# A change to a kernel

A Trainium2 kernel in raw Bass. Each change is traced through the code before it is run; then its result is given, and at the end why.

## The inputs

From the reference program:

~~~python
kernel_name = 'mk_early_fusion_d1_tok_img768_r4_32d4cd'
~~~

The reference program's inputs, by name, type and shape:

~~~text
x: float32 [8, 3, 64, 64]
txt: float32 [8, 128, 192]
L0_tok_W0: float32 [64, 48]
L0_tok_b0: float32 [64]
L0_tok_W1: float32 [64, 192]
L0_tok_b1: float32 [64]
L0_tok_W2: float32 [64, 768]
L0_tok_b2: float32 [64]
L0_tok_Wf: float32 [192, 192]
L0_tok_bf: float32 [192]
L0_tok_idx0: int32 [4096]
L0_tok_idx1: int32 [1024]
L0_tok_idx2: int32 [256]
L0_attn_w_qkv: float32 [12, 3, 192, 64]
L0_attn_w_o: float32 [768, 192]
L0_ffn_Wr: float32 [8, 192]
L0_ffn_Wi: float32 [8, 768, 192]
L0_ffn_bi: float32 [8, 768]
L0_ffn_Wo: float32 [8, 192, 768]
L0_ffn_bo: float32 [8, 192]
~~~

## The kernel

This version passes the check below. Parts that the changes do not touch are left out, as marked.

~~~python
from contextlib import ExitStack
import numpy as np
import concourse.bass as bass
from concourse import mybir
F32 = mybir.dt.float32
F32R = mybir.dt.float32r
I32 = mybir.dt.int32
U32 = mybir.dt.uint32
ALU = mybir.AluOpType
ACT = mybir.ActivationFunctionType
AX_X = mybir.AxisListType.X
P = 128
B = 8
IMG, CH, GP = 64, 3, 16
TOK_IMG = IMG * IMG // GP
TOK_TXT = 128
SEQ = TOK_IMG + TOK_TXT
D = 192
KH = D // 2
MT = SEQ // P
NT = B * MT
NTOK = NT * P
HEADS, DH = 12, 64
NPAIR = HEADS // 2
DI = HEADS * DH
EMB = 64
E = 8
F = 768
FT = F // P
FH = F // 2
NBLK = 2 * NT + E
NBLK_LOADED = NBLK + 4
ROW = D + 2
EPS = 1e-5
PRIMED = 1
class FillCount:
    AHEAD = 5
    PER_BATCH = (12, 11)
    def __init__(self, engine, free):
        self.engine, self.free, self.n = engine, free, [0, 0]
        self.ahead = 0
    def enter_loop(self):
        assert self.n == [self.AHEAD] * 2
        self.ahead, self.n = self.AHEAD, [0, 0]
    def done(self, j, b):
        return b * self.PER_BATCH[j] * (self.ahead > 0) + self.ahead + self.n[j]
    def next(self, j, b):
        self.engine.wait_ge(self.free[j], self.done(j, b) + PRIMED)
        self.n[j] += 1
        return j
    def settled(self, b):
        for j in range(2):
            self.engine.wait_ge(self.free[j], self.done(j, b) + PRIMED)
def fused_layer_kernel(nc, xp0, xp1, xp2, txt, W0T, b0, W1T, b1, W2T, b2, WfT, bf, idx0, idx1, idx2,
                       wqkv, wo, WrT, WiT, bi, WoT, bo, base2, ident_c, tri_c, A1, A2, expert_of, keep,
                       block_no, dest_c, xg_init, xg, z, out):
    ctx = ExitStack()
    def sb(stack, name, shape, dt=F32):
        return stack.enter_context(nc.sbuf_tensor(name, shape, dt))
    def sem(name):
        return ctx.enter_context(nc.semaphore(name))
    with ctx:
        h = sb(ctx, "h", [P, NT + MT, D])
        wi = sb(ctx, "wi", [KH + 1, 2, E * F])
        wo2 = sb(ctx, "wo2", [P, E * FT, D])
        ident = sb(ctx, "ident", [P, P])
        tri = sb(ctx, "tri", [P, P])
        ones = sb(ctx, "ones", [P, P])
# ... lines 69 to 102 left out
        wq = [sb(at, f"wq{s}", [KH, 2, 3 * DI], F32R) for s in range(2)]
        wot = sb(at, "wot", [P, NPAIR, D])
        xnb = sb(at, "xnb", [P, MT, D])
        xb = [sb(at, f"xb{s}", [KH, 2, SEQ], F32R) for s in range(2)]
        v = sb(at, "v", [P, MT, DI])
        qT = [[sb(at, f"qT{i}{s}", [P, SEQ], F32R) for s in range(2)] for i in range(2)]
        kz = [[[sb(at, f"kz{i}{j}{s}", [P, SEQ], F32R) for s in range(2)] for j in range(2)] for i in range(2)]
        pr = [sb(at, f"pr{i}", [P, MT, SEQ]) for i in range(2)]
        pT = sb(at, "pT", [P, MT, SEQ])
        nmax = sb(at, "nmax", [P, 2, MT])
# ... lines 113 to 153 left out
        bank = [ctx.enter_context(nc.psum_tensor(f"bank{i}", [P, 512], F32)) for i in range(8)]
# ... lines 155 to 163 left out
        x_full = [sem("projection0_ready"), sem("projection1_ready")]
        x_hi = [sem("projection0_high_part_ready"), sem("projection1_high_part_ready")]
        w_split, w_high = sem("attention_weights_split"), sem("attention_weights_high_parts")
        x_free = [sem("projection0_copied"), sem("projection1_copied")]
        s_full, s_max, exp_done = sem("scores_ready"), sem("max_ready"), [sem(f"exp_done{m}") for m in range(MT)]
        r_ready, p_ready, p_free = sem("sum_inverted"), sem("probs_ready"), [sem("probs0_used"), sem("probs1_used")]
        t_full, t_free = sem("probs_transposed"), [sem("transpose0_copied"), sem("transpose1_copied")]
# ... lines 171 to 191 left out
        def staged(kt, part):
            if kt == 0:
                return oT[0:KH, 2 * part:2 * part + 2, :].rearrange("p a b -> p (a b)")
            return v[0:KH, part, :]
        @block.sync
        def _(sp):
# ... lines 198 to 219 left out
            for kt in range(2):
                for part in range(3):
                    sp.dma_start(staged(kt, part), wqkv[:, kt, part * DI:(part + 1) * DI]).then_inc(s_attw, 16)
            sp.dma_start(wot[:], wo).then_inc(s_attw, 16)
            sp.wait_ge(h_done, B * MT)
# ... lines 225 to 255 left out
        def _(pool):
# ... lines 257 to 274 left out
            for i in range(2):
                for s in range(2):
                    pool.memset(kz[i][0][s][DH:P, :].bitcast(F32), 0.0).then_inc(s_setup, 1)
                    pool.memset(kz[i][1][s][0:DH, :].bitcast(F32), 0.0).then_inc(s_setup, 1)
            pool.wait_ge(h_done, B * MT)
            for u in range(2):
# ... lines 281 to 283 left out
            pool.wait_ge(r_ln, 6)
            pool.wait_ge(r_copy, 6 + PRIMED)
            for c in range(2):
                for t in range(NT):
                    pool.indirect_dma_start(out=xg, out_offset=bass.IndirectOffsetOnAxis(ap=sloti[:, c, t:t + 1], axis=0),
                                            in_=xn[c][:, t, :], in_offset=None).then_inc(s_scat, 16)
            with pool.Fori(0, NBLK // 2) as i:
                for u in range(2):
                    pool.wait_ge(b_yw, 2 * i + u + 1)
                    pool.nop(nofuse=True)
                    pool.indirect_dma_start(out=z, out_offset=bass.IndirectOffsetOnAxis(ap=dst[u][:, 0:1].bitcast(I32), axis=0),
                                            in_=yv[u][:], in_offset=None).then_inc(b_scat[u], 16)
                    pool.wait_ge(b_scat[u], 16 * (i + 1))
                    pool.sem_inc(y_free[u], 1)
        @block.tensor
        def _(pe):
# ... lines 300 to 303 left out
            def start_product(first):
                if first >= 4:
                    pe.wait_ge(t_ev, first - 3)
# ... lines 307 to 340 left out
            for b in range(0, B, 2):
                start_product(k)
                pe.matmul(bank[k % 4][0:EMB, :], w0[:], g0t[:, b * TOK_IMG:(b + 2) * TOK_IMG],
                          start=True, stop=True).then_inc(t_pe, 1)
                k += 1
            for b in range(0, B, 2):
                start_product(k)
                for j in range(2):
                    last = pe.matmul(bank[k % 4][EMB:P, j * TOK_IMG:(j + 1) * TOK_IMG],
                                     e1[:, (b + j) * 64:(b + j + 1) * 64], a1[:], start=True, stop=True)
                last.then_inc(t_pe, 1)
                k += 1
            for b in range(0, B, 2):
                start_product(k)
                for j in range(2):
                    last = pe.matmul(bank[k % 4][0:EMB, j * TOK_IMG:(j + 1) * TOK_IMG],
                                     e2[:], a2[:, b + j, :], start=True, stop=True)
                last.then_inc(t_pe, 1)
                k += 1
            pe.wait_ge(t_ev, 22)
            for b in range(B):
                for a in range(2):
                    start_product(k)
                    c0 = b * TOK_IMG + a * P
                    pe.matmul(bank[k % 4][:, 0:D], ya[:, c0:c0 + P], wfa[:], start=True, stop=False)
                    pe.matmul(bank[k % 4][:, 0:D], yb[:, c0:c0 + P], wfb[:], start=False, stop=True).then_inc(t_pe, 1)
                    k += 1
            PB = [bank[0], bank[1]]
            SB = bank[2:5]
            TB = bank[5:7]
            OB = bank[7]
            pe.wait_ge(s_attw, 16 * 7)
            pe.wait_ge(w_split, 6)
            pe.wait_ge(s_setup, 11)
            PARTS = ((0, 0), (0, 1), (1, 0))
            fills = FillCount(pe, x_free)
            def split_product(o, lhsT, rhs, kts):
                steps_ = [(kt, a, c) for kt in range(kts) for a, c in PARTS]
                for i, (kt, a, c) in enumerate(steps_):
                    last = pe.matmul(o, lhsT(kt, a), rhs(kt, c), start=i == 0, stop=i == len(steps_) - 1)
                return last
            def transpose_tokens(b, nth):
                pe.wait_ge(a_xn, nth + 1)
                for kt in range(2):
                    o = PB[fills.next(kt, b)]
                    for m in range(MT):
                        last = pe.transpose(o[0:KH, m * P:(m + 1) * P], xnb[:, m, kt * KH:(kt + 1) * KH], ident[:])
                    last.then_inc(x_full[kt], 1)
            def values(b):
                fills.settled(b)
                for m in range(MT):
                    for j in range(2):
                        o = PB[fills.next(j, b)]
                        c0 = 2 * DI + j * 384
                        split_product(o[:, 0:384], lambda kt, a: xb[a][:, kt, m * P:(m + 1) * P],
                                      lambda kt, c: wq[c][:, kt, c0:c0 + 384], 2).then_inc(x_full[j], 1)
            def project(b, p):
                for j in range(2):
                    o = PB[fills.next(j, b)]
                    c0 = j * DI + p * P
                    split_product(o[:, 0:SEQ], lambda kt, a: wq[a][:, kt, c0:c0 + P],
                                  lambda kt, c: xb[c][:, kt, :], 2).then_inc(x_full[j], 1)
            def score(b, n):
                p = n // 2
                if n % 2 == 0:
                    fills.settled(b)
                for m in range(MT):
                    pe.wait_ge(exp_done[m], b * HEADS + n + PRIMED)
                    split_product(SB[m][:, 0:SEQ], lambda kt, a: qT[p % 2][a][:, m * P:(m + 1) * P],
                                  lambda kt, c: kz[p % 2][n % 2][c][:], 1).then_inc(s_full, 1)
            transpose_tokens(0, 0)
            values(0)
            project(0, 0)
            score(0, 0)
            fills.enter_loop()
            with pe.Fori(0, B) as b:
                for n in range(HEADS):
                    p = n // 2
                    if n % 2 == 0 and p + 1 < NPAIR:
                        project(b, p + 1)
                    if n + 1 < HEADS:
                        score(b, n + 1)
                    if n == HEADS - 2:
                        transpose_tokens(b, b + 1)
                    pe.wait_ge(p_ready, b * HEADS + n + 1)
                    for j in range(MT):
                        e = n * MT + j
                        pe.wait_ge(t_free[e % 2], b * (HEADS * MT // 2) + e // 2 + PRIMED)
                        for m in range(MT):
                            last = pe.transpose(TB[e % 2][:, m * P:(m + 1) * P], pr[n % 2][:, m, j * P:(j + 1) * P], ident[:])
                        last.then_inc(t_full, 1)
                    if n % 2 == 0:
                        pe.wait_ge(o_free, b * NPAIR + p + PRIMED)
                    for j in range(MT):
                        e = n * MT + j
                        pe.wait_ge(t_free[e % 2], b * (HEADS * MT // 2) + e // 2 + 1 + PRIMED)
                        last = pe.matmul(OB[(n % 2) * DH:(n % 2) * DH + DH, 0:SEQ], v[:, j, n * DH:(n + 1) * DH],
                                         pT[:, j, :], start=j == 0, stop=j == MT - 1)
                        if j == 0:
                            last.then_inc(p_free[n % 2], 1)
                    if n % 2 == 1:
                        last.then_inc(o_full, 1)
                values(b)
                project(b, 0)
                score(b, HEADS)
                pe.wait_ge(o_free, b * NPAIR + NPAIR + PRIMED)
                for m in range(MT):
                    o = PB[fills.next(m % 2, b)]
                    for p in range(NPAIR):
                        last = pe.matmul(o[:, 0:D], oT[:, p, m * P:(m + 1) * P], wot[:, p, :], start=p == 0, stop=p == NPAIR - 1)
                    last.then_inc(x_full[m % 2], 1)
            pe.wait_ge(h_done, B * MT)
            with pe.Fori(0, NT // 4) as g:
                pe.wait_ge(r_ln, g + 1)
                pe.wait_ge(r_Tev, 2 * g + PRIMED)
                for kt in range(2):
                    for j in range(4):
                        last = pe.transpose(bank[kt][0:KH, j * P:(j + 1) * P], st[:, j, kt * KH:(kt + 1) * KH], ident[:])
                    last.then_inc(r_T, 1)
                pe.wait_ge(r_Tev, 2 * g + 2 + PRIMED)
                pe.wait_ge(r_logev, g + PRIMED)
                for j in range(4):
                    for kt in range(2):
# ... lines 464 to 466 left out
            pe.wait_ge(r_m, 1)
            pe.matmul(bank[0][:, 0:E * NT], tri[:], msum[:], start=True, stop=True)
            pe.matmul(bank[1][:, 0:E * NT], ones[:], msum[:], start=True, stop=True).then_inc(r_cnt, 1)
            HB, TT, YB, XB = bank[0:2], bank[2:4], bank[4:6], bank[6]
            def block_transpose(n, u):
                pe.wait_ge(b_load[u], 16 * ((n - u) // 2 + 1) if isinstance(n, int) else 8 * (n - u) + 16)
                pe.wait_ge(b_xev, n + PRIMED)
                for kt in range(2):
                    last = pe.transpose(XB[0:KH, kt * P:(kt + 1) * P], xr[u][:, kt * KH:(kt + 1) * KH], ident[:])
                last.then_inc(b_x, 1)
            def hidden(n, u, expert):
                pe.wait_ge(b_xev, n + 1 + PRIMED)
                for f in range(2):
                    cols = bass.ds(expert * F + f * FH, FH)
                    pe.matmul(HB[f][:, 0:FH], xT[u][0:KH, 0, :], wi[0:KH, 0, cols], start=True, stop=False)
                    pe.matmul(HB[f][:, 0:FH], xT[u][:, 1, :], wi[:, 1, cols], start=False, stop=True).then_inc(b_h, 1)
            def expert_of_block(n):
                return pe.value_load(bex[0:1, bass.ds(n, 1)], min_val=0, max_val=E - 1)
            pe.wait_ge(s_moew, 64)
            pe.wait_ge(s_setup, 13)
# ... lines 487 to 490 left out
            with pe.Fori(0, NBLK // 2) as i:
                ex = [expert_of_block(2 * i + u) for u in range(3)]
                for u in range(2):
                    n = 2 * i + u
                    for f in range(2):
                        pe.wait_ge(b_g, 2 * n + f + 1)
                        pe.wait_ge(b_tev, 2 * n + PRIMED)
                        for j in range(3):
                            last = pe.transpose(TT[f][:, j * P:(j + 1) * P], hs[:, (3 * f + j) * P:(3 * f + j + 1) * P], ident[:])
                        last.then_inc(b_t, 1)
                    block_transpose(n + 2, u)
                    hidden(n + 1, 1 - u, ex[u + 1])
                    pe.wait_ge(b_yev, n + PRIMED)
                    for j in range(FT):
                        if j % 3 == 0:
                            pe.wait_ge(b_tev, 2 * n + j // 3 + 1 + PRIMED)
                        last = pe.matmul(YB[u][:, 0:D], hT[:, j, :], wo2[:, bass.ds(ex[u] * FT + j, 1), :].rearrange("p o d -> p (o d)"),
                                         start=j == 0, stop=j == FT - 1)
                    last.then_inc(b_y, 1)
        @block.scalar
        def _(act):
            def tok_copy(k, out_, in_, bias=None):
                act.wait_ge(t_pe, k + 1)
                act.wait_ge(t_ev, k)
                if bias is None:
                    act.activation(out_, in_, ACT.Copy).then_inc(t_ev, 1)
                else:
                    act.activation(out_, in_, ACT.Identity, bias=bias).then_inc(t_ev, 1)
# ... lines 519 to 545 left out
            for kt in range(2):
                for part in range(3):
                    if kt == part == 0:
                        act.wait_ge(s_attw, 16 * 7)
                    act.activation(wq[0][:, kt, part * DI:(part + 1) * DI], staged(kt, part), ACT.Copy).then_inc(w_high, 1)
            seen = FillCount(act, None)
            def full(j, b):
                act.wait_ge(x_full[j], seen.done(j, b) + 1)
                seen.n[j] += 1
            def tokens(b):
                for kt in range(2):
                    full(kt, b)
                    act.activation(xb[0][:, kt, :], bank[kt][0:KH, 0:SEQ], ACT.Copy).then_inc(x_hi[kt], 1)
            def values(b):
                for m in range(MT):
                    full(0, b)
                    act.activation(v[:, m, 0:384], bank[0][:, 0:384], ACT.Copy).then_inc(x_free[0], 1)
                    seen.n[1] += 1
            def projected(b, p):
                full(0, b)
                act.activation(qT[p % 2][0][:], bank[0][:, 0:SEQ], ACT.Copy, scale=DH ** -0.5).then_inc(x_hi[0], 1)
                full(1, b)
                act.activation(kz[p % 2][0][0][0:DH, :], bank[1][0:DH, 0:SEQ], ACT.Copy)
                act.activation(kz[p % 2][1][0][DH:P, :], bank[1][DH:P, 0:SEQ], ACT.Copy).then_inc(x_hi[1], 1)
            def exps(b, n):
                act.wait_ge(p_free[n % 2], b * (HEADS // 2) + n // 2 + PRIMED)
                for m in range(MT):
                    act.wait_ge(s_max, b * HEADS * MT + n * MT + m + 1)
                    act.activation(pr[n % 2][:, m, :], bank[2 + m][:, 0:SEQ], ACT.Exp, bias=nmax[:, n % 2, m:m + 1],
                                   accum_out=rsum[:, n % 2, m:m + 1]).then_inc(exp_done[m], 1)
            tokens(0)
            act.wait_ge(w_split, 6)
            values(0)
            projected(0, 0)
            exps(0, 0)
            seen.enter_loop()
            with act.Fori(0, B) as b:
                for n in range(HEADS):
                    if n % 2 == 0 and n // 2 + 1 < NPAIR:
                        projected(b, n // 2 + 1)
                    if n + 1 < HEADS:
                        exps(b, n + 1)
                    if n == HEADS - 2:
                        tokens(b)
                    e = n * MT + 1
                    act.wait_ge(t_full, b * HEADS * MT + e + 1)
                    act.activation(pT[:, 1, :], bank[5 + e % 2][:, 0:SEQ], ACT.Copy).then_inc(t_free[e % 2], 1)
                values(b)
                projected(b, 0)
                exps(b, HEADS)
            act.wait_ge(ln_var, 2)
            act.activation(rstd[:], mv[:, :, 1], ACT.Sqrt, bias=epsc[:]).then_inc(ln_std, 1)
            with act.Fori(0, NT // 4) as g:
                act.wait_ge(r_T, 2 * g + 1 + PRIMED)
                act.activation(xt[:, 0, :], bank[0][0:KH, :], ACT.Copy).then_inc(r_Tev, 1)
                act.wait_ge(r_ln, g + 1)
                for c in range(2):
                    last = act.activation(xn[c][:, bass.ds(g * 4, 4), 0:D], st[:], ACT.Copy)
                last.then_inc(r_copy, 1)
            act.wait_ge(r_d, 1)
# ... lines 606 to 615 left out
        def _(dve):
# ... lines 617 to 630 left out
            dve.engine_nop().then_inc(t_h, 16)
            def layer_stats(done):
                for t in range(NT + MT):
                    last = dve.bn_stats(stats[:, t, :], h[:, t, :])
                last.then_inc(ln_chain, 1)
                dve.wait_ge(ln_chain, done)
                for t in range(NT + MT):
                    last = dve.bn_aggr(mv[:, t, :], stats[:, t, :])
                last.then_inc(ln_var, 1)
                dve.wait_ge(ln_var, done)
            dve.wait_ge(s_txt, 16 * B)
            layer_stats(1)
# ... lines 643 to 645 left out
            for kt in range(2):
                for part in range(3):
                    dve.wait_ge(w_high, kt * 3 + part + 1)
                    cols = slice(part * DI, (part + 1) * DI)
                    dve.tensor_tensor(wq[1][:, kt, cols], staged(kt, part), wq[0][:, kt, cols].bitcast(F32), ALU.subtract).then_inc(w_split, 1)
            seen = FillCount(dve, None)
            def high(j, b, per, ahead):
                dve.wait_ge(x_hi[j], highs[j] + (2 if seen.ahead else 0) + b * 7 * (seen.ahead > 0) + 1)
                highs[j] += 1
                seen.n[j] += 1
            highs = [0, 0]
            def full(j, b):
                dve.wait_ge(x_full[j], seen.done(j, b) + 1)
                seen.n[j] += 1
            def normalised(nth):
                for m in range(MT):
                    t = nth * MT + m
                    last = dve.tensor_scalar(xnb[:, m, :], h_flat[:, bass.ds(t * D, D)], mv[:, bass.ds(t, 1), 0:1].rearrange("p o d -> p (o d)"),
                                             rstd[:, bass.ds(t, 1)], ALU.subtract, ALU.mult)
                last.then_inc(a_xn, 1)
            def tokens(b):
                for kt in range(2):
                    high(kt, b, 7, 2)
                    dve.tensor_tensor(xb[1][:, kt, :], bank[kt][0:KH, 0:SEQ], xb[0][:, kt, :].bitcast(F32), ALU.subtract).then_inc(x_free[kt], 1)
            def values(b):
                for m in range(MT):
                    full(1, b)
                    dve.tensor_copy(v[:, m, 384:768], bank[1][:, 0:384]).then_inc(x_free[1], 1)
                    seen.n[0] += 1
            def projected(b, p):
                high(0, b, 7, 2)
                dve.scalar_tensor_tensor(out=qT[p % 2][1][:], in0=bank[0][:, 0:SEQ], scalar=DH ** -0.5, in1=qT[p % 2][0][:].bitcast(F32),
                                         op0=ALU.mult, op1=ALU.subtract).then_inc(x_free[0], 1)
                high(1, b, 7, 2)
                for j, rows in ((0, slice(0, DH)), (1, slice(DH, P))):
                    last = dve.tensor_tensor(kz[p % 2][j][1][rows, :], bank[1][rows, 0:SEQ], kz[p % 2][j][0][rows, :].bitcast(F32), ALU.subtract)
                last.then_inc(x_free[1], 1)
            def maxes(b, n):
                for m in range(MT):
                    dve.wait_ge(s_full, b * HEADS * MT + n * MT + m + 1)
                    dve.tensor_reduce(nmax[:, n % 2, m:m + 1], bank[2 + m][:, 0:SEQ], AX_X, ALU.max, negate=True).then_inc(s_max, 1)
            def normalise(b, n):
                for m in range(MT):
                    dve.wait_ge(exp_done[m], b * HEADS + n + 1 + PRIMED)
                dve.reciprocal(rinv[:, n % 2, :], rsum[:, n % 2, :]).then_inc(r_ready, 1)
                dve.wait_ge(r_ready, b * HEADS + n + 1)
                for m in range(MT):
                    last = dve.tensor_scalar(pr[n % 2][:, m, :], pr[n % 2][:, m, :], rinv[:, n % 2, m:m + 1], None, ALU.mult)
                last.then_inc(p_ready, 1)
            normalised(0)
            tokens(0)
            values(0)
            projected(0, 0)
            maxes(0, 0)
            normalise(0, 0)
            seen.enter_loop()
            highs[:] = [0, 0]
            with dve.Fori(0, B) as b:
                for n in range(HEADS):
                    p = n // 2
                    if n % 2 == 0 and p + 1 < NPAIR:
                        projected(b, p + 1)
                    if n + 1 < HEADS:
                        maxes(b, n + 1)
                    if n == HEADS - 3:
                        normalised(b + 1)
                    if n == HEADS - 2:
                        tokens(b)
                    for j in (0, 2):
                        e = n * MT + j
                        dve.wait_ge(t_full, b * HEADS * MT + e + 1)
                        dve.tensor_copy(pT[:, j, :], bank[5 + e % 2][:, 0:SEQ]).then_inc(t_free[e % 2], 1)
                    if n + 1 < HEADS:
                        normalise(b, n + 1)
                    if n % 2 == 1:
                        dve.wait_ge(o_full, b * NPAIR + p + 1)
                        dve.tensor_copy(oT[:, p, :], bank[7][:, 0:SEQ]).then_inc(o_free, 1)
                values(b)
                projected(b, 0)
                maxes(b, HEADS)
                for m in range(MT):
                    full(m % 2, b)
                    t = b * MT + m
                    dst_ = h_flat[:, bass.ds(t * D, D)]
                    dve.tensor_tensor(dst_, dst_, bank[m % 2][:, 0:D], ALU.add).then_inc(x_free[m % 2], 1)
                normalise(b, HEADS)
                assert seen.n == list(FillCount.PER_BATCH)
            for j in range(2):
                dve.wait_ge(x_free[j], FillCount.AHEAD + B * FillCount.PER_BATCH[j] + PRIMED)
            dve.wait_ge(p_ready, B * HEADS + 1)
            dve.engine_nop().then_inc(h_done, B * MT)
            layer_stats(2)
# ... lines 738 to 740 left out
            with dve.Fori(0, NT // 4) as g:
                dve.wait_ge(r_T, 2 * g + PRIMED)
                dve.wait_ge(r_copy, g + PRIMED)
                for j in range(4):
                    t = g * 4 + j
                    last = dve.tensor_scalar(st[:, j, :], h_flat[:, bass.ds(t * D, D)], mv[:, bass.ds(t, 1), 0:1].rearrange("p o d -> p (o d)"),
                                             rstd[:, bass.ds(t, 1)], ALU.subtract, ALU.mult)
                last.then_inc(r_ln, 1)
                dve.wait_ge(r_T, 2 * g + 2 + PRIMED)
                dve.tensor_copy(xt[:, 1, :], bank[1][0:KH, :]).then_inc(r_Tev, 1)
                dve.wait_ge(r_log, g + 1)
                dve.tensor_copy(logits[:, bass.ds(g * 4, 4), :].rearrange("p t e -> p (t e)"), bank[2][:, 0:4 * E]).then_inc(r_logev, 1)
            dve.wait_ge(r_logev, NT // 4 + PRIMED)
            steps = [0]
            def step(instruction):
                steps[0] += 1
                instruction.then_inc(r_chain, 1)
                dve.wait_ge(r_chain, steps[0])
            for t in range(NT):
                last = dve.max(mx8[:, t, :], logits[:, t, :])
            step(last)
            for t in range(NT):
                last = dve.max_index(ix8[:, t, :], mx8[:, t, :], logits[:, t, :])
            step(last)
            dve.tensor_tensor(wts[:, 0, :], mx8[:, :, 1], mx8[:, :, 0], ALU.subtract).then_inc(r_d, 1)
            dve.wait_ge(s_attw, 16 * 11)
            for c in range(2):
# ... lines 768 to 804 left out
            def block_copy(u, it):
                dve.wait_ge(b_x, 2 * it + u + 1)
                dve.tensor_copy(xT[u][0:KH, :, :], bank[6][0:KH, 0:2 * P].rearrange("p (k n) -> p k n", k=2)).then_inc(b_xev, 1)
            def address_copy(u, it):
                dve.wait_ge(b_load[u], 16 * (it + 1))
                dve.tensor_copy(dst_next[u][:].bitcast(I32), xr[u][:, D:ROW].bitcast(I32)).then_inc(b_addr, 1)
# ... lines 811 to 814 left out
            with dve.Fori(0, NBLK // 2) as i:
                ex = [dve.value_load(bex[0:1, bass.ds(2 * i + u, 1)], min_val=0, max_val=E - 1) for u in range(2)]
                for u in range(2):
# ... lines 818 to 820 left out
                    block_copy(u, i + 1)
                    dve.wait_ge(y_free[u], i + PRIMED)
                    dve.wait_ge(b_addr, 2 * i + u + 1)
                    dve.tensor_copy(dst[u][:].bitcast(I32), dst_next[u][:].bitcast(I32)).then_inc(b_dst, 1)
                    dve.wait_ge(b_y, 2 * i + u + 1)
                    dve.tensor_tensor(yv[u][:], bank[4 + u][:, 0:D], bo_bc[:, bass.ds(ex[u] * D, D)], ALU.add).then_inc(b_yev, 1)
                    dve.wait_ge(b_yev, 2 * i + u + 1 + PRIMED)
                    dve.wait_ge(b_dst, 2 * i + u + 1)
                    dve.tensor_scalar(yv[u][:], yv[u][:], dst[u][:, 1:2], None, ALU.mult).then_inc(b_yw, 1)
                    address_copy(u, i + 1)
            for b in range(B):
# ... lines 832 to 836 left out
def interpolation(n_in, n_out):
    pos = (np.arange(n_out, dtype=np.float32) + np.float32(0.5)) * np.float32(n_in / n_out) - np.float32(0.5)
    pos = np.clip(pos, 0.0, n_in - 1).astype(np.float32)
    lo = np.floor(pos).astype(np.int64)
    hi = np.minimum(lo + 1, n_in - 1)
    w = (pos - lo).astype(np.float32)
    m = np.zeros((n_in, n_out), np.float32)
    m[lo, np.arange(n_out)] += np.float32(1.0) - w
    m[hi, np.arange(n_out)] += w
    return m
# ... lines 847 to 867 left out
def kernel(x, txt, L0_tok_W0, L0_tok_b0, L0_tok_W1, L0_tok_b1, L0_tok_W2, L0_tok_b2, L0_tok_Wf, L0_tok_bf,
# ... lines 869 to 873 left out
    def patches(p):
        n = IMG // p
        return x.reshape(B, CH, n, p, n, p).transpose(2, 4, 0, 3, 5, 1)
    def halves(w):
        return w.reshape(2, KH, -1).transpose(1, 0, 2)
# ... lines 879 to 900 left out
    for name, value in arrays.items():
        value = np.ascontiguousarray(value)
        given["in_" + name] = value
        aps[name] = nc.dram_tensor("in_" + name, value.shape, mybir.dt.from_np(value.dtype), kind="ExternalInput").ap()
    aps["xg"] = nc.dram_tensor("routed_rows", (NBLK_LOADED * P, ROW), F32, kind="Internal").ap()
    aps["z"] = nc.dram_tensor("routed_results", (2 * NTOK + NBLK_LOADED * P, D), F32, kind="Internal").ap()
    aps["out"] = nc.dram_tensor("out_0", (B, SEQ, D), F32, kind="ExternalOutput").ap()
# ... lines 908 to 911 left out
~~~

## The check

Each version is built for the chip and then run in the instruction-level simulator with its race detector on. The run must end, and the outputs must be finite and agree with the reference within bounds. A version can fail by a data race, a semaphore race, a deadlock, NaN or inf, wrong values, a read of memory that it has not written, or a refusal by the build. The simulator fills memory that was never written with NaN and refuses most reads of bytes that still belong to an earlier tile.

## Change 1, to the kernel above

~~~diff
--- before.py
+++ after.py
@@ -34,16 +34,18 @@
 EPS = 1e-5
 PRIMED = 1
 class FillCount:
-    AHEAD = 5
-    PER_BATCH = (12, 11)
-    def __init__(self, engine, free):
+    def __init__(self, engine, free, ahead, per_batch):
         self.engine, self.free, self.n = engine, free, [0, 0]
-        self.ahead = 0
+        self.ahead, self.per_batch, self.in_loop = ahead, per_batch, False
     def enter_loop(self):
-        assert self.n == [self.AHEAD] * 2
-        self.ahead, self.n = self.AHEAD, [0, 0]
+        assert self.n == list(self.ahead)
+        self.in_loop, self.n = True, [0, 0]
+    def leave_loop(self):
+        assert self.n == list(self.per_batch)
     def done(self, j, b):
-        return b * self.PER_BATCH[j] * (self.ahead > 0) + self.ahead + self.n[j]
+        if not self.in_loop:
+            return self.n[j]
+        return b * self.per_batch[j] + self.ahead[j] + self.n[j]
     def next(self, j, b):
         self.engine.wait_ge(self.free[j], self.done(j, b) + PRIMED)
         self.n[j] += 1
@@ -51,6 +53,8 @@
     def settled(self, b):
         for j in range(2):
             self.engine.wait_ge(self.free[j], self.done(j, b) + PRIMED)
+FILLS = ((6, 5), (12, 11))
+SPLIT_FILLS = ((3, 2), (7, 7))
 def fused_layer_kernel(nc, xp0, xp1, xp2, txt, W0T, b0, W1T, b1, W2T, b2, WfT, bf, idx0, idx1, idx2,
                        wqkv, wo, WrT, WiT, bi, WoT, bo, base2, ident_c, tri_c, A1, A2, expert_of, keep,
                        block_no, dest_c, xg_init, xg, z, out):
@@ -373,7 +377,7 @@
             pe.wait_ge(w_split, 6)
             pe.wait_ge(s_setup, 11)
             PARTS = ((0, 0), (0, 1), (1, 0))
-            fills = FillCount(pe, x_free)
+            fills = FillCount(pe, x_free, *FILLS)
             def split_product(o, lhsT, rhs, kts):
                 steps_ = [(kt, a, c) for kt in range(kts) for a, c in PARTS]
                 for i, (kt, a, c) in enumerate(steps_):
@@ -386,49 +390,64 @@
                     for m in range(MT):
                         last = pe.transpose(o[0:KH, m * P:(m + 1) * P], xnb[:, m, kt * KH:(kt + 1) * KH], ident[:])
                     last.then_inc(x_full[kt], 1)
-            def values(b):
-                fills.settled(b)
-                for m in range(MT):
-                    for j in range(2):
-                        o = PB[fills.next(j, b)]
-                        c0 = 2 * DI + j * 384
-                        split_product(o[:, 0:384], lambda kt, a: xb[a][:, kt, m * P:(m + 1) * P],
-                                      lambda kt, c: wq[c][:, kt, c0:c0 + 384], 2).then_inc(x_full[j], 1)
-            def project(b, p):
+            def values(b, m, j):
+                o = PB[fills.next(j, b)]
+                c0 = 2 * DI + j * 384
+                split_product(o[:, 0:384], lambda kt, a: xb[a][:, kt, m * P:(m + 1) * P],
+                              lambda kt, c: wq[c][:, kt, c0:c0 + 384], 2).then_inc(x_full[j], 1)
+            def project(b, p, j):
+                o = PB[fills.next(j, b)]
+                c0 = j * DI + p * P
+                split_product(o[:, 0:SEQ], lambda kt, a: wq[a][:, kt, c0:c0 + P],
+                              lambda kt, c: xb[c][:, kt, :], 2).then_inc(x_full[j], 1)
+            def score(b, n, m):
+                p = n // 2
+                pe.wait_ge(exp_done[m], b * HEADS + n + PRIMED)
+                split_product(SB[m][:, 0:SEQ], lambda kt, a: qT[p % 2][a][:, m * P:(m + 1) * P],
+                              lambda kt, c: kz[p % 2][n % 2][c][:], 1).then_inc(s_full, 1)
+            def transpose_probs(b, n, j):
+                e = n * MT + j
+                pe.wait_ge(t_free[e % 2], b * (HEADS * MT // 2) + e // 2 + PRIMED)
+                for m in range(MT):
+                    last = pe.transpose(TB[e % 2][:, m * P:(m + 1) * P], pr[n % 2][:, m, j * P:(j + 1) * P], ident[:])
+                last.then_inc(t_full, 1)
+            def fill(b, n):
+                if n % 2 == 1 and n <= 7:
+                    project(b, (n + 1) // 2 + 1, 0)
+                elif n % 2 == 0 and n <= 8:
+                    project(b, n // 2 + 1, 1)
+                if n == 8:
+                    transpose_tokens(b, b + 1)
+                elif n == 9:
+                    fills.settled(b)
+                    project(b, 0, 0)
+                    project(b, 0, 1)
+                elif n == 10:
+                    values(b, 0, 0)
+            transpose_tokens(0, 0)
+            fills.settled(0)
+            for m in range(MT):
                 for j in range(2):
-                    o = PB[fills.next(j, b)]
-                    c0 = j * DI + p * P
-                    split_product(o[:, 0:SEQ], lambda kt, a: wq[a][:, kt, c0:c0 + P],
-                                  lambda kt, c: xb[c][:, kt, :], 2).then_inc(x_full[j], 1)
-            def score(b, n):
-                p = n // 2
-                if n % 2 == 0:
-                    fills.settled(b)
-                for m in range(MT):
-                    pe.wait_ge(exp_done[m], b * HEADS + n + PRIMED)
-                    split_product(SB[m][:, 0:SEQ], lambda kt, a: qT[p % 2][a][:, m * P:(m + 1) * P],
-                                  lambda kt, c: kz[p % 2][n % 2][c][:], 1).then_inc(s_full, 1)
-            transpose_tokens(0, 0)
-            values(0)
-            project(0, 0)
-            score(0, 0)
+                    values(0, m, j)
+            project(0, 0, 0)
+            project(0, 0, 1)
+            project(0, 1, 0)
+            fills.settled(0)
+            for m in range(MT):
+                score(0, 0, m)
             fills.enter_loop()
             with pe.Fori(0, B) as b:
                 for n in range(HEADS):
                     p = n // 2
-                    if n % 2 == 0 and p + 1 < NPAIR:
-                        project(b, p + 1)
-                    if n + 1 < HEADS:
-                        score(b, n + 1)
-                    if n == HEADS - 2:
-                        transpose_tokens(b, b + 1)
                     pe.wait_ge(p_ready, b * HEADS + n + 1)
-                    for j in range(MT):
-                        e = n * MT + j
-                        pe.wait_ge(t_free[e % 2], b * (HEADS * MT // 2) + e // 2 + PRIMED)
-                        for m in range(MT):
-                            last = pe.transpose(TB[e % 2][:, m * P:(m + 1) * P], pr[n % 2][:, m, j * P:(j + 1) * P], ident[:])
-                        last.then_inc(t_full, 1)
+                    transpose_probs(b, n, 0)
+                    transpose_probs(b, n, 1)
+                    if n % 2 == 1:
+                        fills.settled(b)
+                    score(b, n + 1, 0)
+                    transpose_probs(b, n, 2)
+                    score(b, n + 1, 1)
+                    score(b, n + 1, 2)
                     if n % 2 == 0:
                         pe.wait_ge(o_free, b * NPAIR + p + PRIMED)
                     for j in range(MT):
@@ -440,15 +459,19 @@
                             last.then_inc(p_free[n % 2], 1)
                     if n % 2 == 1:
                         last.then_inc(o_full, 1)
-                values(b)
-                project(b, 0)
-                score(b, HEADS)
+                    fill(b, n)
+                for m in range(MT):
+                    for j in range(2):
+                        if (m, j) != (0, 0):
+                            values(b, m, j)
                 pe.wait_ge(o_free, b * NPAIR + NPAIR + PRIMED)
                 for m in range(MT):
                     o = PB[fills.next(m % 2, b)]
                     for p in range(NPAIR):
                         last = pe.matmul(o[:, 0:D], oT[:, p, m * P:(m + 1) * P], wot[:, p, :], start=p == 0, stop=p == NPAIR - 1)
                     last.then_inc(x_full[m % 2], 1)
+                project(b, 1, 0)
+                fills.leave_loop()
             pe.wait_ge(h_done, B * MT)
             with pe.Fori(0, NT // 4) as g:
                 pe.wait_ge(r_ln, g + 1)
@@ -548,7 +571,7 @@
                     if kt == part == 0:
                         act.wait_ge(s_attw, 16 * 7)
                     act.activation(wq[0][:, kt, part * DI:(part + 1) * DI], staged(kt, part), ACT.Copy).then_inc(w_high, 1)
-            seen = FillCount(act, None)
+            seen = FillCount(act, None, *FILLS)
             def full(j, b):
                 act.wait_ge(x_full[j], seen.done(j, b) + 1)
                 seen.n[j] += 1
@@ -556,17 +579,31 @@
                 for kt in range(2):
                     full(kt, b)
                     act.activation(xb[0][:, kt, :], bank[kt][0:KH, 0:SEQ], ACT.Copy).then_inc(x_hi[kt], 1)
-            def values(b):
-                for m in range(MT):
+            def values(b, m, j):
+                if j == 0:
                     full(0, b)
                     act.activation(v[:, m, 0:384], bank[0][:, 0:384], ACT.Copy).then_inc(x_free[0], 1)
+                else:
                     seen.n[1] += 1
-            def projected(b, p):
-                full(0, b)
-                act.activation(qT[p % 2][0][:], bank[0][:, 0:SEQ], ACT.Copy, scale=DH ** -0.5).then_inc(x_hi[0], 1)
-                full(1, b)
-                act.activation(kz[p % 2][0][0][0:DH, :], bank[1][0:DH, 0:SEQ], ACT.Copy)
-                act.activation(kz[p % 2][1][0][DH:P, :], bank[1][DH:P, 0:SEQ], ACT.Copy).then_inc(x_hi[1], 1)
+            def projected(b, p, j):
+                full(j, b)
+                if j == 0:
+                    act.activation(qT[p % 2][0][:], bank[0][:, 0:SEQ], ACT.Copy, scale=DH ** -0.5).then_inc(x_hi[0], 1)
+                else:
+                    act.activation(kz[p % 2][0][0][0:DH, :], bank[1][0:DH, 0:SEQ], ACT.Copy)
+                    act.activation(kz[p % 2][1][0][DH:P, :], bank[1][DH:P, 0:SEQ], ACT.Copy).then_inc(x_hi[1], 1)
+            def fill_copied(b, n):
+                if n % 2 == 1 and n <= 7:
+                    projected(b, (n + 1) // 2 + 1, 0)
+                elif n % 2 == 0 and n <= 8:
+                    projected(b, n // 2 + 1, 1)
+                if n == 8:
+                    tokens(b)
+                elif n == 9:
+                    projected(b, 0, 0)
+                    projected(b, 0, 1)
+                elif n == 10:
+                    values(b, 0, 0)
             def exps(b, n):
                 act.wait_ge(p_free[n % 2], b * (HEADS // 2) + n // 2 + PRIMED)
                 for m in range(MT):
@@ -575,24 +612,30 @@
                                    accum_out=rsum[:, n % 2, m:m + 1]).then_inc(exp_done[m], 1)
             tokens(0)
             act.wait_ge(w_split, 6)
-            values(0)
-            projected(0, 0)
+            for m in range(MT):
+                for j in range(2):
+                    values(0, m, j)
+            projected(0, 0, 0)
+            projected(0, 0, 1)
+            projected(0, 1, 0)
             exps(0, 0)
             seen.enter_loop()
             with act.Fori(0, B) as b:
                 for n in range(HEADS):
-                    if n % 2 == 0 and n // 2 + 1 < NPAIR:
-                        projected(b, n // 2 + 1)
-                    if n + 1 < HEADS:
-                        exps(b, n + 1)
-                    if n == HEADS - 2:
-                        tokens(b)
+                    if n > 0:
+                        fill_copied(b, n - 1)
                     e = n * MT + 1
                     act.wait_ge(t_full, b * HEADS * MT + e + 1)
                     act.activation(pT[:, 1, :], bank[5 + e % 2][:, 0:SEQ], ACT.Copy).then_inc(t_free[e % 2], 1)
-                values(b)
-                projected(b, 0)
-                exps(b, HEADS)
+                    exps(b, n + 1)
+                for m in range(MT):
+                    for j in range(2):
+                        if (m, j) != (0, 0):
+                            values(b, m, j)
+                for m in range(MT):
+                    seen.n[m % 2] += 1
+                projected(b, 1, 0)
+                seen.leave_loop()
             act.wait_ge(ln_var, 2)
             act.activation(rstd[:], mv[:, :, 1], ACT.Sqrt, bias=epsc[:]).then_inc(ln_std, 1)
             with act.Fori(0, NT // 4) as g:
@@ -648,12 +691,12 @@
                     dve.wait_ge(w_high, kt * 3 + part + 1)
                     cols = slice(part * DI, (part + 1) * DI)
                     dve.tensor_tensor(wq[1][:, kt, cols], staged(kt, part), wq[0][:, kt, cols].bitcast(F32), ALU.subtract).then_inc(w_split, 1)
-            seen = FillCount(dve, None)
-            def high(j, b, per, ahead):
-                dve.wait_ge(x_hi[j], highs[j] + (2 if seen.ahead else 0) + b * 7 * (seen.ahead > 0) + 1)
-                highs[j] += 1
+            seen = FillCount(dve, None, *FILLS)
+            highs = FillCount(dve, None, *SPLIT_FILLS)
+            def high(j, b):
+                dve.wait_ge(x_hi[j], highs.done(j, b) + 1)
+                highs.n[j] += 1
                 seen.n[j] += 1
-            highs = [0, 0]
             def full(j, b):
                 dve.wait_ge(x_full[j], seen.done(j, b) + 1)
                 seen.n[j] += 1
@@ -665,25 +708,42 @@
                 last.then_inc(a_xn, 1)
             def tokens(b):
                 for kt in range(2):
-                    high(kt, b, 7, 2)
+                    high(kt, b)
                     dve.tensor_tensor(xb[1][:, kt, :], bank[kt][0:KH, 0:SEQ], xb[0][:, kt, :].bitcast(F32), ALU.subtract).then_inc(x_free[kt], 1)
-            def values(b):
-                for m in range(MT):
+            def values(b, m, j):
+                if j == 1:
                     full(1, b)
                     dve.tensor_copy(v[:, m, 384:768], bank[1][:, 0:384]).then_inc(x_free[1], 1)
+                else:
                     seen.n[0] += 1
-            def projected(b, p):
-                high(0, b, 7, 2)
-                dve.scalar_tensor_tensor(out=qT[p % 2][1][:], in0=bank[0][:, 0:SEQ], scalar=DH ** -0.5, in1=qT[p % 2][0][:].bitcast(F32),
-                                         op0=ALU.mult, op1=ALU.subtract).then_inc(x_free[0], 1)
-                high(1, b, 7, 2)
-                for j, rows in ((0, slice(0, DH)), (1, slice(DH, P))):
-                    last = dve.tensor_tensor(kz[p % 2][j][1][rows, :], bank[1][rows, 0:SEQ], kz[p % 2][j][0][rows, :].bitcast(F32), ALU.subtract)
-                last.then_inc(x_free[1], 1)
-            def maxes(b, n):
-                for m in range(MT):
-                    dve.wait_ge(s_full, b * HEADS * MT + n * MT + m + 1)
-                    dve.tensor_reduce(nmax[:, n % 2, m:m + 1], bank[2 + m][:, 0:SEQ], AX_X, ALU.max, negate=True).then_inc(s_max, 1)
+            def projected(b, p, j):
+                high(j, b)
+                if j == 0:
+                    dve.scalar_tensor_tensor(out=qT[p % 2][1][:], in0=bank[0][:, 0:SEQ], scalar=DH ** -0.5, in1=qT[p % 2][0][:].bitcast(F32),
+                                             op0=ALU.mult, op1=ALU.subtract).then_inc(x_free[0], 1)
+                else:
+                    for i, rows in ((0, slice(0, DH)), (1, slice(DH, P))):
+                        last = dve.tensor_tensor(kz[p % 2][i][1][rows, :], bank[1][rows, 0:SEQ], kz[p % 2][i][0][rows, :].bitcast(F32), ALU.subtract)
+                    last.then_inc(x_free[1], 1)
+            def fill_copied(b, n):
+                if n % 2 == 1 and n <= 7:
+                    projected(b, (n + 1) // 2 + 1, 0)
+                elif n % 2 == 0 and n <= 8:
+                    projected(b, n // 2 + 1, 1)
+                if n == 8:
+                    tokens(b)
+                elif n == 9:
+                    projected(b, 0, 0)
+                    projected(b, 0, 1)
+                elif n == 10:
+                    values(b, 0, 0)
+            def row_max(b, n, m):
+                dve.wait_ge(s_full, b * HEADS * MT + n * MT + m + 1)
+                dve.tensor_reduce(nmax[:, n % 2, m:m + 1], bank[2 + m][:, 0:SEQ], AX_X, ALU.max, negate=True).then_inc(s_max, 1)
+            def probs_copied(b, n, j):
+                e = n * MT + j
+                dve.wait_ge(t_full, b * HEADS * MT + e + 1)
+                dve.tensor_copy(pT[:, j, :], bank[5 + e % 2][:, 0:SEQ]).then_inc(t_free[e % 2], 1)
             def normalise(b, n):
                 for m in range(MT):
                     dve.wait_ge(exp_done[m], b * HEADS + n + 1 + PRIMED)
@@ -694,44 +754,47 @@
                 last.then_inc(p_ready, 1)
             normalised(0)
             tokens(0)
-            values(0)
-            projected(0, 0)
-            maxes(0, 0)
+            for m in range(MT):
+                for j in range(2):
+                    values(0, m, j)
+            projected(0, 0, 0)
+            projected(0, 0, 1)
+            projected(0, 1, 0)
+            for m in range(MT):
+                row_max(0, 0, m)
             normalise(0, 0)
             seen.enter_loop()
-            highs[:] = [0, 0]
+            highs.enter_loop()
             with dve.Fori(0, B) as b:
                 for n in range(HEADS):
                     p = n // 2
-                    if n % 2 == 0 and p + 1 < NPAIR:
-                        projected(b, p + 1)
-                    if n + 1 < HEADS:
-                        maxes(b, n + 1)
-                    if n == HEADS - 3:
+                    probs_copied(b, n, 0)
+                    if n > 0:
+                        fill_copied(b, n - 1)
+                    row_max(b, n + 1, 0)
+                    probs_copied(b, n, 2)
+                    row_max(b, n + 1, 1)
+                    row_max(b, n + 1, 2)
+                    normalise(b, n + 1)
+                    if n == 6:
                         normalised(b + 1)
-                    if n == HEADS - 2:
-                        tokens(b)
-                    for j in (0, 2):
-                        e = n * MT + j
-                        dve.wait_ge(t_full, b * HEADS * MT + e + 1)
-                        dve.tensor_copy(pT[:, j, :], bank[5 + e % 2][:, 0:SEQ]).then_inc(t_free[e % 2], 1)
-                    if n + 1 < HEADS:
-                        normalise(b, n + 1)
                     if n % 2 == 1:
                         dve.wait_ge(o_full, b * NPAIR + p + 1)
                         dve.tensor_copy(oT[:, p, :], bank[7][:, 0:SEQ]).then_inc(o_free, 1)
-                values(b)
-                projected(b, 0)
-                maxes(b, HEADS)
+                for m in range(MT):
+                    for j in range(2):
+                        if (m, j) != (0, 0):
+                            values(b, m, j)
                 for m in range(MT):
                     full(m % 2, b)
                     t = b * MT + m
                     dst_ = h_flat[:, bass.ds(t * D, D)]
                     dve.tensor_tensor(dst_, dst_, bank[m % 2][:, 0:D], ALU.add).then_inc(x_free[m % 2], 1)
-                normalise(b, HEADS)
-                assert seen.n == list(FillCount.PER_BATCH)
+                projected(b, 1, 0)
+                seen.leave_loop()
+                highs.leave_loop()
             for j in range(2):
-                dve.wait_ge(x_free[j], FillCount.AHEAD + B * FillCount.PER_BATCH[j] + PRIMED)
+                dve.wait_ge(x_free[j], FILLS[0][j] + B * FILLS[1][j] + PRIMED)
             dve.wait_ge(p_ready, B * HEADS + 1)
             dve.engine_nop().then_inc(h_done, B * MT)
             layer_stats(2)
~~~

### Trace

1. The hunks in the diff's order.
- `FillCount` takes `ahead` and `per_batch` pairs, an `in_loop` flag and `leave_loop`; semaphores `x_full`, `x_free`, `x_hi`.
- New constants `FILLS = ((6, 5), (12, 11))` and `SPLIT_FILLS = ((3, 2), (7, 7))`.
- PE: `values`, `project` and `score` become single steps, with new `transpose_probs` and `fill`; banks 0-1 (projections), 2-4 (scores), 5-6 (transposes).
- PE loop: the body is reordered to transposes, scores of n+1, the value product, then `fill(b, n)`; a tail follows the heads.
- ACT: per-step `values` and `projected`, `fill_copied(b, n - 1)` at the head of each iteration, `exps(b, n + 1)` after the `pT` copy.
- DVE: `highs` becomes a `FillCount`; `row_max` and `probs_copied` are split; `fill_copied(b, n - 1)` follows `probs_copied(b, n, 0)`; `normalised(b + 1)` moves to n == 6.
- DVE end: the last `x_free` wait uses `FILLS`.

2. Do the trace-time asserts hold? Prologue, bank 0: tokens 1, values 3, project(0,0,0), project(0,1,0) = 6. Bank 1: 1 + 3 + 1 = 5. Per batch, bank 0: n = 1, 3, 5, 7 give 4, tokens 1, n = 9 gives 1, values 3, output product m = 0, 2 gives 2, project(b,1,0) 1, total 12. Bank 1: n = 0, 2, 4, 6, 8 give 5, then 1 + 1 + 3 + 1 = 11. Splits: prologue 3 and 2, batch 4+1+1+1 = 7 and 5+1+1 = 7. ACT adds its skipped fills by `seen.n[m % 2] += 1` and in `values`; DVE counts through `high`, `full` and the `else` branch. All asserts are met, and the fill order per bank is the same on the three engines.

3. Is `qT`/`kz` overwritten too early? Pair 2's q is projected in fill(1), into `qT[0]`. The last reader of pair 0 is score(b,1,·), issued at n = 0, earlier on PE. The Trainium skill's TensorE page says matmuls start and complete in program order, so `x_full` from the projection implies those reads ended. Pair 2's k comes in fill(2), and score(b,4) at n = 3 is behind `fills.settled(b)`. Last trip: pair 5 k in fill(8), score(b,10) at n = 9 after settled; next batch's pair 0 in fill(9), score(b,12) at n = 11 after settled. These close.

4. Is `v` replaced while still read? fill(10) recomputes `v[:, 0, 0:384]`, heads 0 to 5, whose products ended at n = 5. The remaining values come after n = 11. The next batch's first product is covered because `o = PB[fills.next(m % 2, b)]` for m = 0 and m = 1 waits for values(2,0) and values(2,1) to be copied. This closes.

5. Are score banks, `nmax`, `rsum` and `pT` safe? score(b,n+1,m) waits `exp_done[m]` for head n. `row_max(b, n+1)` writes `nmax[:, (n+1)%2]` after DVE's normalise(n-1) waited for all exps of that slot. `exps(b, n + 1)` waits `p_free`, incremented by the product of head n-1. `pT` copies for head n wait `t_full`, raised by transposes that PE issues after the product of head n-1. Closed.

6. Can the ordinary iteration run? Take n = 1, b = 0. PE issues transposes e = 3 and e = 4 and then `fills.settled(b)`, needing `x_free[1]` ≥ 5 + 1 + 1 = 7. DVE passes `probs_copied(0, 1, 0)` on `t_full` ≥ 4, which is e = 3, then runs `fill_copied(0, 0)`, raising `x_free[1]` to 7. PE goes on. Transpose e = 5 needs e = 3 copied, which DVE has done. This shape is sound: the DVE release of a fill made in iteration n needs transpose (n+1, 0), and PE reaches that only once fill(n) has been wholly issued.

7. That condition raises a question: does any fill(n) use one bank twice? At n = 9, bank 0 and bank 1 are each used once; its `settled` covers tokens already freed by the settled ahead of score(b,10). At n = 10, bank 0 is used once. At n = 8 there are two calls: `project(b, n // 2 + 1, 1)`, that is project(b,5,1) in bank 1, then `transpose_tokens(b, b + 1)`, which loops kt = 0, 1 with `o = PB[fills.next(kt, b)]`. Bank 1 is used twice.

8. The numbers at b = 0, n = 8. Before project(b,5,1), `n[1]` = 4 (n = 0, 2, 4, 6); its `next` waits `x_free[1]` ≥ 5 + 4 + 1 = 10, met by the priming, five prologue copies and four loop copies. Then `n[1]` = 5. The token transpose kt = 0 uses bank 0 and passes. For kt = 1, `next` waits `x_free[1]` ≥ 5 + 5 + 1 = 11. The eleventh increment must come from the copy of project(b,5,1).

9. Who makes that increment? In `projected` with j = 1 it is DVE's `last.then_inc(x_free[1], 1)`; ACT raises only `x_hi[1]`. ACT reaches it at the start of its iteration 9 with `fill_copied(b, 8)` and is not in the way. On DVE the call stands in iteration 9 behind `probs_copied(b, n, 0)`, which does `dve.wait_ge(t_full, b * HEADS * MT + e + 1)` with e = 27, that is `t_full` ≥ 28. PE has raised `t_full` to 27 through head 8. The 28th comes from `transpose_probs(b, n, 0)` of n = 9, behind fill(8) in PE's stream.

10. Could something else release it? DVE's iteration 8 runs `fill_copied(b, 7)`, which is project(5, 0), in bank 0. The other `x_free[1]` increments in DVE come later, and ACT has none for bank 1. The priming lines are left out, but PRIMED = 1 and a one-bank buffer make every `next` require all earlier fills to be released. The old order had no such cycle: DVE ran `projected` before its `t_full` waits, and `tokens(b)` also stood before them.

11. Forecast. The cycle is PE on `x_free[1]` ≥ 11, DVE on `t_full` ≥ 28, then ACT on the tokens' second `x_full`. It is met on every schedule in the first batch at head 8, since both waits sit in fixed program order. No race or wrong access was found ahead of it. The version should hang.

Verdict before the run: it deadlocks (chance of passing: 3 in 100).

### Result

The version deadlocked.

~~~text
DeadlockException: Deadlock detected!
simulate(): machine quiescent with 18 timeline(s) still parked — deadlock:
  core 0 I-1297: parked on SemWait { wait: SyncWait { sync_type: semaphore, id: 126, ant_name: Some("projection1_copied"), wait_mode: sem_ge_reg, wait_value: None, wait_reg: Some("PE_tmp_1294") }, receive_overhead_ns: 29 }
  core 0 I-2199: parked on SemWait { wait: SyncWait { sync_type: semaphore, id: 120, ant_name: Some("projection1_ready"), wait_mode: sem_ge_reg, wait_value: None, wait_reg: Some("Activation_tmp_2196") }, receive_overhead_ns: 8 }
  core 0 I-2843: parked on SemWait { wait: SyncWait { sync_type: semaphore, id: 136, ant_name: Some("probs_transposed"), wait_mode: sem_ge_reg, wait_value: None, wait_reg: Some("DVE_tmp_2818") }, receive_overhead_ns: 7 }
[cut]
~~~

## Trying a fix

Steps 7 to 9 found it: PE parks on `projection1_copied` (11), DVE on `probs_transposed` (28), ACT on `projection1_ready`. The cut message prints registers, not counts. Each fill needs distinct banks, so tokens move to 9, pair 0 to 10, and the first value product to the tail.

~~~diff
--- before.py
+++ after.py
@@ -417,12 +417,10 @@
                 elif n % 2 == 0 and n <= 8:
                     project(b, n // 2 + 1, 1)
-                if n == 8:
+                if n == 9:
                     transpose_tokens(b, b + 1)
-                elif n == 9:
+                elif n == 10:
                     fills.settled(b)
                     project(b, 0, 0)
                     project(b, 0, 1)
-                elif n == 10:
-                    values(b, 0, 0)
             transpose_tokens(0, 0)
             fills.settled(0)
@@ -463,6 +461,5 @@
                 for m in range(MT):
                     for j in range(2):
-                        if (m, j) != (0, 0):
-                            values(b, m, j)
+                        values(b, m, j)
                 pe.wait_ge(o_free, b * NPAIR + NPAIR + PRIMED)
                 for m in range(MT):
@@ -598,11 +595,9 @@
                 elif n % 2 == 0 and n <= 8:
                     projected(b, n // 2 + 1, 1)
-                if n == 8:
+                if n == 9:
                     tokens(b)
-                elif n == 9:
+                elif n == 10:
                     projected(b, 0, 0)
                     projected(b, 0, 1)
-                elif n == 10:
-                    values(b, 0, 0)
             def exps(b, n):
                 act.wait_ge(p_free[n % 2], b * (HEADS // 2) + n // 2 + PRIMED)
@@ -631,6 +626,5 @@
                 for m in range(MT):
                     for j in range(2):
-                        if (m, j) != (0, 0):
-                            values(b, m, j)
+                        values(b, m, j)
                 for m in range(MT):
                     seen.n[m % 2] += 1
@@ -731,11 +725,9 @@
                 elif n % 2 == 0 and n <= 8:
                     projected(b, n // 2 + 1, 1)
-                if n == 8:
+                if n == 9:
                     tokens(b)
-                elif n == 9:
+                elif n == 10:
                     projected(b, 0, 0)
                     projected(b, 0, 1)
-                elif n == 10:
-                    values(b, 0, 0)
             def row_max(b, n, m):
                 dve.wait_ge(s_full, b * HEADS * MT + n * MT + m + 1)
@@ -784,6 +776,5 @@
                 for m in range(MT):
                     for j in range(2):
-                        if (m, j) != (0, 0):
-                            values(b, m, j)
+                        values(b, m, j)
                 for m in range(MT):
                     full(m % 2, b)
~~~

Each fill now uses a bank at most once, and its copies need only transposes that PE issues before its next `settled`. The tokens are settled before pair 0 is projected in fill 10, and pair 0 before `score(b, 12, 0)`. Totals stay 12 and 11, with 7 splits per bank. The tail's value copies stand behind no later transpose. The remaining risk is a race that the early deadlock hid in the reordered stream; none was found in the printed lines. Chance of passing: 88 in 100.

The patched version passed the check.

The pass confirms that with at most one use of each bank per `fill` the stream completes on all three engines, with no race reported in the new order; the patched version was not run on a chip. The patch cures the fault. It gives up the value product that stood in head 10, which joins the tail, and puts the tokens and pair 0 one head later. No hunk was tested alone.

## Why change 1 failed

A bank of projections is one deep: `next` waits until every earlier fill of it is released. A release that stands on DVE behind the next iteration's `probs_copied(b, n, 0)` cannot serve a second fill of that bank in the same `fill`. Before the change, DVE's copies of the tokens and of pairs 1 to 5 stood ahead of its `t_full` waits of the same iteration. The Trainium skill's page on hangs lists unsatisfiable semaphore waits as a cause, so a chip would hang too (not run).

The trace in hindsight. Steps 7 to 9 decided it: a `fill` that uses one bank twice, and the counts 11 and 28. Recounted, the four loop fills of bank 1 before head 8 (n = 0, 2, 4, 6), the five prologue fills and the 27 transposes all agree. Step 11 lists ACT in the cycle, but ACT only waits behind PE: the cycle is PE and DVE. The result settles step 10's doubt that the left-out priming lines might release the bank. The patched version moves the tokens, pair 0 and one value product, so steps 3, 4 and 7 need their heads recounted for it. Its pass fits the closures in steps 2 to 5, though no run tests each one alone.

To carry over. When work moves into a per-iteration slot whose consumer frees the buffer only after a signal the producer raises in its next iteration, check that nothing in a slot waits for the release of a fill made in that same slot, as a second fill of the same one-deep buffer does.
